# A change to a kernel

A Trainium2 kernel in raw Bass. Each change is traced through the code before it is run; then its result is given, and at the end why.

## The inputs

The reference program's inputs, by name, type and shape:

~~~text
x: float32 [32, 64, 256]
ctx_2048: float32 [32, 64, 256]
mask_BxS2_bf1: bool [32, 64]
L0_attn_wq: float32 [256, 256]
L0_attn_bq: float32 [256]
L0_attn_wk: float32 [256, 256]
L0_attn_bk: float32 [256]
L0_attn_wv: float32 [256, 256]
L0_attn_bv: float32 [256]
L0_attn_wo: float32 [256, 256]
L0_attn_bo: float32 [256]
L0_xattn_Wq: float32 [256, 256]
L0_xattn_Wk: float32 [256, 64]
L0_xattn_Wv: float32 [256, 64]
L0_xattn_Wo: float32 [256, 256]
L0_ffn_gate_w: float32 [8, 256]
L0_ffn_w_gate: float32 [8, 256, 176]
L0_ffn_w_up: float32 [8, 256, 176]
L0_ffn_w_down: float32 [8, 176, 256]
L0_ffn_shgate_w: float32 [256]
L0_ffn_shw_gate: float32 [256, 352]
L0_ffn_shw_up: float32 [256, 352]
L0_ffn_shw_down: float32 [352, 256]
~~~

## The kernel

This version passes the check below. Parts that the changes do not touch are left out, as marked.

~~~python
from contextlib import ExitStack
import numpy as np
import concourse.bass as bass
from concourse import mybir
F32 = mybir.dt.float32
U32 = mybir.dt.uint32
I32 = mybir.dt.int32
U8 = mybir.dt.uint8
BF16 = mybir.dt.bfloat16
F32R = mybir.dt.float32r
ALU = mybir.AluOpType
ACT = mybir.ActivationFunctionType
AX = mybir.AxisListType
P = 128
B, S, D = 32, 64, 256
TILES = B * S // P
KC = D // P
HEADS, DH = 16, 16
GROUPS = 4
SEQS = P // S
HALF = HEADS // 2
NE, H = 8, 176
HC = H // 2
HS = 352
HS_LAST = HS - 2 * P
ROUTE = NE + 1
SLOT_TILES = 2 * TILES + NE - 1
SPARE = SLOT_TILES * P + 2
REGION = B * S + P
ZERO_ROW = NE * REGION
ROW = D + 5
BATCHES = ((0, 12), (12, 4))
DRAIN_SHARED = 3
EARLY_SHARED = 10
PAIRS = TILES // 2
CHOICE_PARTS = {"nmx": 1, "prec": 1, "prob": NE, "is_top": NE, "top_e": 1, "sum": 1, "w_second": 1}
CHOICE_COLS = sum(CHOICE_PARTS.values())
W_GU = 0
W_DOWN = W_GU + NE * KC * 2 * H
W_SHGATE = W_DOWN + NE * 2 * D
W_SHUP = W_SHGATE + KC * HS
W_SHDOWN = W_SHUP + KC * HS
W_END = W_SHDOWN + 3 * D
FIRST_SPLIT = 1
W_PARTS = 14
WARM_UP = 7
W_PART = -(-W_END // (2 * W_PARTS)) * 2
W_ALL = W_PART * W_PARTS
STEADY = range(6, TILES - 2)
LN_EPS = 1e-5
DEN_EPS = 1e-8
BIG = float(np.finfo(np.float32).max)
def wait(eng, sem, count):
    if isinstance(count, int) and count <= 0:
        return
    eng.wait_ge(sem, count)
def has(t, ahead):
    return not isinstance(t, int) or 0 <= t + ahead < TILES
def splits(t):
    return not isinstance(t, int) or 0 <= t - FIRST_SPLIT < W_PARTS
def attention_iterations(eng, body, last, before_0, before_1):
    for t in range(-1, STEADY.start):
# ... lines 63 to 77 left out
def build(nc, a, out):
    with ExitStack() as ctx:
        def sb(name, shape, dt=F32):
            return ctx.enter_context(nc.sbuf_tensor(name, shape, dt))
        def sem(name):
            return ctx.enter_context(nc.semaphore(name))
# ... lines 84 to 137 left out
        with ExitStack() as projections:
            def sb_proj(name, shape, dt=F32):
                return projections.enter_context(nc.sbuf_tensor(name, shape, dt))
# ... lines 141 to 171 left out
        with ExitStack() as attention:
            def sb_attn(name, shape, dt=F32):
                return attention.enter_context(nc.sbuf_tensor(name, shape, dt))
# ... lines 175 to 221 left out
        xs_d = nc.dram_tensor("xs_rows", (ZERO_ROW + P, ROW), F32).ap()
        y_d = nc.dram_tensor("y_rows", (SPARE + 2 * B * S, D), F32).ap()
        ps = ctx.enter_context(nc.psum_tensor("ps", [P, 8, 512], F32))
        A0, A1, A2, A3, B0, B1, B2, B3 = range(8)
        TX, GT, UP, HT, DN, LG = 0, 1, 3, 5, 6, 7
        RANKS = (A0, LG)
        choice_of_batch = (ps[:, A2, :], choice1)
        EX, EG, EH, ED = 0, 2, 4, 6
        names = """x_first x_second x_rest w_kv b_kv w_q w_cross const_in ident_in heads_in mask_in ctx_in0 ctx_in1 w_out consts_v consts_p early_exp
            ln1_st ln1_mv ln1_ve ln1_rs ln1_done xn1T_mm xn1T_ready kv_mm q_mm k1_ready ke_ready kf_ready
            v_ready q1_ready qe_ready qf_ready kvs_mm kvs_ready numden_mm den_ready rden_ready o_ready oT_mm oT_ready
            attn_mm xbo_ready x1_ready
            ln2_st ln2_mv ln2_ve ln2_rs ln2_done xn2T_mm xn2T_ready ckv_mm q2_mm kbd_ready vbd_ready q2T_ready
            scores_mm bias_ready sc_ready smax_ready sub_ready exp_ready rsum_ready o2_ready o2T_mm
            prT_mm prT_ready pv_mm o2T_ready xo_mm x2_ready
# ... lines 237 to 246 left out
        sm = {n: sem(n) for n in names.split()}
# ... lines 248 to 252 left out
        W_OUT, W_CROSS, W_MASK, W_CONST = 2, 4, 3 + SEQS, 11
# ... lines 254 to 346 left out
        def _(pool):
            nc.gpsimd.memset(neg_half[:, :], -0.5).then_inc(sm["consts_p"], 1)
            nc.gpsimd.memset(eps[:, :], LN_EPS).then_inc(sm["consts_p"], 1)
            pool.wait_ge(sm["consts_p"], 2)
            def rstd(mv, ve, rs, mv_sem, ve_sem, rs_sem, n):
                pool.wait_ge(mv_sem, n)
                nc.gpsimd.tensor_tensor(ve, mv, eps[:, :], ALU.add).then_inc(ve_sem, 1)
                pool.wait_ge(ve_sem, n)
                nc.gpsimd.tensor_tensor(rs, ve, neg_half[:, :], ALU.pow).then_inc(rs_sem, 1)
            def rstd1(t):
                wait(pool, sm["ln1_done"], t)
                rstd(mv1[:, 1:2], st1[:, 0:1], rs1[:, :], sm["ln1_mv"], sm["ln1_ve"], sm["ln1_rs"], t + 1)
            def rstd2(t):
                wait(pool, sm["ln2_done"], t)
                rstd(mv2[:, 1:2], st2[:, 0:1], rs2[:, :], sm["ln2_mv"], sm["ln2_ve"], sm["ln2_rs"], t + 1)
            def rstd3(t):
                wait(pool, sm["ln3_rs"], t)
                rstd(mv3[:, 1:2], ve3[:, :], rs3[:, bass.ds(t, 1)], sm["ln3_mv"], sm["ln3_ve"], sm["ln3_rs"], t + 1)
                pool.wait_ge(sm["neg_mean_ready"], t + 1)
                pool.wait_ge(sm["ln3_rs"], t + 1)
                nc.gpsimd.tensor_tensor(nb3[:, bass.ds(t, 1)], neg_mean3[:, :], rs3[:, bass.ds(t, 1)], ALU.mult).then_inc(sm["ln3_nb"], 1)
            def add_bo(t):
                pool.wait_ge(sm["ln1_done"], t + 1)
                xt = x_all[:, bass.ds(t, 1), :].rearrange("p t d -> p (t d)")
                nc.gpsimd.tensor_tensor(xt, xt, bo[:, :], ALU.add).then_inc(sm["xbo_ready"], 1)
            def score_bias(t):
                wait(pool, sm["sc_ready"], t)
                ko = spread(key_off[:, bass.ds(t, 1), :], 1, HEADS)
                nc.gpsimd.tensor_tensor(bias_t[:, :].rearrange("p (h k) -> p h k", h=HEADS),
                                        alibi[:, :].rearrange("p (h k) -> p h k", h=HEADS), ko,
                                        ALU.add).then_inc(sm["bias_ready"], 1)
            def subtract_max(t):
                pool.wait_ge(sm["smax_ready"], t + 1)
                v = sc[:, :].rearrange("p (h k) -> p h k", h=HEADS)
                nc.gpsimd.tensor_tensor(v, v, spread(smax[:, :].rearrange("p (h o) -> p h o", o=1), 2, S),
                                        ALU.subtract).then_inc(sm["sub_ready"], 1)
            def split_low(c, half):
                pool.wait_ge(sm["w_hi_ready"], c + 1)
                cols = bass.ds(c * W_PART, W_PART)
                nc.gpsimd.tensor_tensor(w_lo[:, cols], w_stage[:, half, :], w_hi[:, cols].bitcast(F32),
                                        ALU.subtract).then_inc(sm["w_lo_ready"], 1)
            def row_ids():
                pool.wait_ge(sm["const_in"], 16 * W_CONST)
                nc.gpsimd.tensor_copy(x_send[:, :, D:D + 1].rearrange("p t o -> p (t o)"), out_rows[:, :]).then_inc(sm["ids_ready"], 1)
                nc.gpsimd.memset(x_send[:, :, D + 2:D + 3], 1.0).then_inc(sm["ids_ready"], 1)
            def send(t, b):
                pool.wait_ge(sm["pos_ready"], b + 1)
                pool.wait_ge(sm["fields_ready"], b + 1)
                pool.wait_ge(sm["ids_ready"], 2)
                pool.wait_ge(sm["row_ready"], t + 1)
                for r in range(2):
                    nc.gpsimd.indirect_dma_start(
                        out=xs_d[:, :], out_offset=bass.IndirectOffsetOnAxis(ap=pos[:, t, r:r + 1], axis=0),
                        in_=x_send[:, t, :], in_offset=None).then_inc(sm["sent"], 16)
            def body(t, q):
                if has(t, -2):
                    subtract_max(t - 2)
                if has(t, 0):
                    add_bo(t)
                if has(t, -1):
                    score_bias(t - 1)
                if has(t, -3):
                    rstd3(t - 3)
                if has(t, 0):
                    rstd2(t)
                if has(t, 2):
                    rstd1(t + 2)
                if splits(t):
                    split_low(t - FIRST_SPLIT, 1 - q)
            nc.gpsimd.memset(zeros[:, :], 0.0).then_inc(sm["zeros_ready"], 1)
            rstd1(0)
            def before_0():
                pool.wait_ge(sm["w_out"], 16 * W_OUT)
            def before_1():
                pool.wait_ge(sm["mask_in"], 16 * W_MASK)
                pool.wait_ge(sm["consts_v"], 11)
                row_ids()
            attention_iterations(pool, body, TILES, before_0, before_1)
            subtract_max(TILES - 2)
            score_bias(TILES - 1)
            rstd3(TILES - 3)
            send(0, 0)
            send(1, 0)
            subtract_max(TILES - 1)
            rstd3(TILES - 2)
            send(2, 0)
            send(3, 0)
            rstd3(TILES - 1)
            for b, (t0, n) in enumerate(BATCHES):
                for t in range(max(t0, 4), t0 + n):
                    send(t, b)
            def scatter_out(i, q):
                pool.wait_ge(sm["out_row_ready"], i + 1)
                pool.wait_ge(sm["e_y_ready"], i + 1)
                alone(pool, sm["pool_passed"])
                nc.gpsimd.indirect_dma_start(
                    out=y_d[:, :], out_offset=bass.IndirectOffsetOnAxis(ap=out_row[:, i:i + 1], axis=0),
                    in_=e_y[:, q, :], in_offset=None).then_inc(sm[f"ys_out{q}"], 16)
            for i in range(SLOT_TILES):
                scatter_out(i, i % 4)
            def sum_y(k):
                pool.wait_ge(sm[f"y_in{k}"], 16)
                nc.gpsimd.tensor_tensor(yg[:, k, :, 0, :], yg[:, k, :, 0, :], yg[:, k, :, 1, :], ALU.add).then_inc(sm["ysum_ready"], 1)
            for k in range(PAIRS):
                sum_y(k)
        @block.tensor
        def _(pe):
            T = nc.tensor
            def transpose_x(t):
                pe.wait_ge(sm["ln1_done"], t + 1)
                wait(pe, sm["xn2T_ready"], t - 1)
                for k in range(KC):
                    mm = T.transpose(ps[:, A0, k * P:(k + 1) * P], xn1[:, k * P:(k + 1) * P], ident[:, :])
                mm.then_inc(sm["xn1T_mm"], 1)
            def project_kv(t):
                pe.wait_ge(sm["xn1T_ready"], t + 1)
                if isinstance(t, int) and t == 0:
                    pe.wait_ge(sm["w_kv"], 16 * KC)
                for k in range(KC):
                    mm = T.matmul(ps[:, A2, :], xn1T[:, k, :], wkv[:, k, :], start=(k == 0), stop=(k == KC - 1))
                mm.then_inc(sm["kv_mm"], 1)
            def project_q(t):
                if isinstance(t, int) and t == 0:
                    pe.wait_ge(sm["w_q"], 16)
                for c in range(KC):
                    for k in range(KC):
                        mm = T.matmul(ps[:, A0, (KC + c) * P:(KC + c + 1) * P], wq[:, k, c * P:(c + 1) * P], xn1T[:, k, :],
                                      start=(k == 0), stop=(k == KC - 1))
                mm.then_inc(sm["q_mm"], 1)
            def key_value(t):
                pe.wait_ge(sm["kf_ready"], t + 1)
                pe.wait_ge(sm["v_ready"], t + 1)
                wait(pe, sm["x1_ready"], t)
                alone(pe, sm["pe_passed"])
                for s in range(SEQS):
                    rows = slice(s * S, (s + 1) * S)
                    for c in range(2):
                        for j in range(4):
                            g = c * 4 + j
                            mm = T.matmul(ps[32 * j:32 * j + 32, (A2, A1)[s], c * 33:c * 33 + 33],
                                          kf[rows, g * 32:g * 32 + 32], vo[rows, g, :], start=True, stop=True)
                mm.then_inc(sm["kvs_mm"], 1)
            def query_kv(t):
                pe.wait_ge(sm["kvs_ready"], t + 1)
                pe.wait_ge(sm["qf_ready"], t + 1)
                for c in range(2):
                    for s in range(SEQS):
                        mm = T.matmul(ps[s * S:(s + 1) * S, A1, c * (P + HALF):(c + 1) * (P + HALF)],
                                      qf[:, c, s * S:(s + 1) * S], kv_bd[:, s, c, :], start=True, stop=True)
                mm.then_inc(sm["numden_mm"], 1)
            def transpose_o(t):
                pe.wait_ge(sm["o_ready"], t + 1)
                for k in range(KC):
                    mm = T.transpose(ps[:, A1, k * P:(k + 1) * P], o[:, k * P:(k + 1) * P], ident[:, :])
                mm.then_inc(sm["oT_mm"], 1)
            def project_attn(t):
                pe.wait_ge(sm["oT_ready"], t + 1)
                for k in range(KC):
                    mm = T.matmul(ps[:, A1, 0:D], oT[:, k, :], wo[:, k, :], start=(k == 0), stop=(k == KC - 1))
                mm.then_inc(sm["attn_mm"], 1)
            def transpose_x2(t):
                pe.wait_ge(sm["q1_ready"], 2 * (t + 2 if has(t, 1) else t + 1))
                pe.wait_ge(sm["ln2_done"], t + 1)
                for k in range(KC):
                    mm = T.transpose(ps[:, A0, k * P:(k + 1) * P], xn2[:, k * P:(k + 1) * P], ident[:, :])
                mm.then_inc(sm["xn2T_mm"], 1)
            def project_ctx(t, q):
                pe.wait_ge(sm[f"ctx_in{q}"], 8 * (t - q) + 16)
                wait(pe, sm["sc_ready"], t)
                for k in range(KC):
                    T.matmul(ps[:, B2, 0:P], xwk[:, k, :], ctxT[:, q, k, :], start=(k == 0), stop=(k == KC - 1))
                for s in range(SEQS):
                    for r in range(2):
                        for k in range(KC):
                            mm = T.matmul(ps[r * S:(r + 1) * S, B2, 256 + s * S:256 + (s + 1) * S],
                                          ctxT[:, q, k, s * S:(s + 1) * S], xwv[:, k, :],
                                          start=(k == 0), stop=(k == KC - 1))
                mm.then_inc(sm["ckv_mm"], 1)
            def project_q2(t):
                pe.wait_ge(sm["xn2T_ready"], t + 1)
                wait(pe, sm["xn3T_ready"], t - 2)
                for c in range(KC):
                    for k in range(KC):
                        mm = T.matmul(ps[:, B3, c * P:(c + 1) * P], xwq[:, k, c * P:(c + 1) * P], xn2T[:, k, :],
                                      start=(k == 0), stop=(k == KC - 1))
                mm.then_inc(sm["q2_mm"], 1)
            def scores(t, c):
                if c == 0:
                    pe.wait_ge(sm["q2T_ready"], t + 1)
                    pe.wait_ge(sm["kbd_ready"], t + 1)
                    pe.wait_ge(sm["vbd_ready"], t + 1)
                    wait(pe, sm["prT_ready"], 2 * t)
                    wait(pe, sm["logits_ready"], t - 2)
                    alone(pe, sm["pe_passed"])
                for j in range(4):
                    q = slice(32 * j, 32 * j + 32)
                    for s in range(SEQS):
                        mm = T.matmul(ps[s * S:(s + 1) * S, B0 + j, c * P:(c + 1) * P],
                                      q2T[q, c, s * S:(s + 1) * S], k_bd[q, :, s * S:(s + 1) * S],
                                      start=True, stop=True)
                if c == 1:
                    mm.then_inc(sm["scores_mm"], 1)
            def transpose_probs(t):
                pe.wait_ge(sm["exp_ready"], t + 1)
                for b in range(8):
                    mm = T.transpose(ps[:, B0 + b // 4, (b % 4) * P:(b % 4 + 1) * P], sc[:, b * P:(b + 1) * P],
                                     ident[:, :])
                mm.then_inc(sm["prT_mm"], 1)
# ... lines 555 to 567 left out
            def transpose_o2(t):
                pe.wait_ge(sm["o2_ready"], t + 1)
                for k in range(KC):
                    mm = T.transpose(ps[:, A3, k * P:(k + 1) * P], o2[:, k * P:(k + 1) * P], ident[:, :])
                mm.then_inc(sm["o2T_mm"], 1)
# ... lines 573 to 577 left out
            def transpose_x3(t):
                pe.wait_ge(sm["ln3_done"], t + 1)
                pe.wait_ge(sm["sc_ready"], min(t + 3, TILES) if isinstance(t, int) else t + 3)
                for k in range(KC):
                    mm = T.transpose(ps[:, B3, k * P:(k + 1) * P], xn3[:, k * P:(k + 1) * P], ident[:, :])
                mm.then_inc(sm["xT_mm"], 1)
            def router(t):
                pe.wait_ge(sm["xn3T_ready"], t + 1)
                if isinstance(t, int):
                    wait(pe, sm["logits_ready"], t)
                pe.wait_ge(sm["vbd_ready"], min(t + 4, TILES) if isinstance(t, int) else t + 4)
                for k in range(KC):
                    mm = T.matmul(ps[:, B2, 0:ROUTE], xn3T[:, k, :], w_route[:, k, :], start=(k == 0), stop=(k == KC - 1))
                mm.then_inc(sm["route_mm"], 1)
            def ranks(b):
                t0, n = BATCHES[b]
                bank = RANKS[b]
                hots = slice(t0 * NE, (t0 + n) * NE)
                pe.wait_ge(sm["hotb_ready"], b + 1)
                for r in range(2):
                    T.matmul(ps[:, bank, 0:n * NE], before_b[:, :], hot_b[:, r, hots], start=(r == 0), stop=(r == 1))
                for r in range(2):
                    mm = T.matmul(ps[:, bank, n * NE:2 * n * NE], ones_b[:, :], hot_b[:, r, hots], start=(r == 0), stop=(r == 1))
                mm.then_inc(sm["rank_mm"], 1)
            def keep_warm(bank, n):
                for _ in range(n):
                    T.matmul(ps[:, bank, 0:D], zeros[:, 0:P], zeros[:, 0:D], start=True, stop=True)
            def fill_warm(t, n):
                if isinstance(t, int) and t < 2:
                    keep_warm(A3, n)
            def body(t, q):
                if has(t, -4):
                    transpose_x3(t - 4)
                if has(t, -1):
                    fill_warm(t, 2)
                if has(t, -1):
                    project_ctx(t - 1, 1 - q)
                if has(t, 0):
                    query_kv(t)
                if has(t, 1):
                    transpose_x(t + 1)
                if has(t, -1):
                    project_q2(t - 1)
                if has(t, 0):
                    fill_warm(t, 1)
                    transpose_o(t)
                if has(t, 1):
                    project_kv(t + 1)
                if has(t, -4):
                    router(t - 4)
                if has(t, -2):
                    transpose_probs(t - 2)
                if has(t, 0):
                    project_attn(t)
                if has(t, 1):
                    project_q(t + 1)
                if has(t, -2):
                    probs_values(t - 2, q)
                if has(t, -1):
                    scores(t - 1, 0)
                if has(t, -2):
                    transpose_o2(t - 2)
                if has(t, -1):
                    scores(t - 1, 1)
                if has(t, 1):
                    key_value(t + 1)
                fill_warm(t, 2)
                if has(t, 1) and not has(t, 0):
                    fill_warm(t, 4)
                if has(t, 0):
                    transpose_x2(t)
                if has(t, -2):
                    project_cross(t - 2)
            def before_0():
                pe.wait_ge(sm["w_out"], 16 * W_OUT)
            def before_1():
                pe.wait_ge(sm["w_cross"], 16 * W_CROSS)
                pe.wait_ge(sm["const_in"], 16 * W_CONST)
                pe.wait_ge(sm["consts_v"], 11)
            pe.wait_ge(sm["zeros_ready"], 1)
            keep_warm(B3, WARM_UP)
            pe.wait_ge(sm["ident_in"], 16)
            attention_iterations(pe, body, TILES, before_0, before_1)
            def product(out_ap, hi, lo, rows, cols, first, last):
                for lhs, rhs, st, en in ((hi, w_hi, first, False), (hi, w_lo, False, False), (lo, w_hi, False, last)):
                    mm = T.matmul(out_ap, lhs, rhs[rows, cols], start=st, stop=en)
                return mm
            def transpose_sx(t):
                pe.wait_ge(sm["row_ready"], t + 1)
                wait(pe, sm["s_xl_ready"], t)
                wait(pe, sm["s_hl_ready"], min(t, DRAIN_SHARED))
                for k in range(KC):
# ... lines 670 to 716 left out
            probs_values(14, 0)
            scores(15, 0)
            scores(15, 1)
            pe.wait_ge(sm["pos_ready"], 1)
            transpose_sh(0, 0, A0)
# ... lines 722 to 811 left out
                    pe.wait_ge(sm["pos_ready"], 2)
                if 1 <= i <= SLOT_TILES:
                    transpose_h(i - 1, 1 - p)
                if i + 2 < SLOT_TILES:
                    transpose_slots(i + 2, (i + 2) % 4)
                if i >= SLOT_TILES - 1:
                    pe.wait_ge(sm["e_xl_ready"], SLOT_TILES)
                    transpose_sx(late + 1)
                if i > SLOT_TILES:
                    transpose_sh(late - 1, (late - 1) % 2)
                if 2 <= i <= SLOT_TILES:
                    expert_down(i - 2, p, expert[i - 2])
            pe.wait_ge(sm["e_y_ready"], SLOT_TILES)
            for t in range(EARLY_SHARED + 2, TILES + 2):
                if t < TILES:
                    shared_gate_up(t, t % 2)
                if t + 1 < TILES:
                    transpose_sx(t + 1)
                if t - 1 < TILES:
                    transpose_sh(t - 1, (t - 1) % 2)
                shared_down(t - 2, t % 2)
        @block.scalar
        def _(act):
            A = nc.scalar
            def k_exp(t):
                act.wait_ge(sm["k1_ready"], t + 1)
                wait(act, sm["kf_ready"], t)
                A.activation(ke[:, :], k1[:, :], ACT.Exp, bias=minus_one[:, :]).then_inc(sm["ke_ready"], 1)
            def q_exp(t):
                act.wait_ge(sm["q_mm"], t + 1)
                if isinstance(t, int) and t == 0:
                    act.wait_ge(sm["consts_v"], 4)
                wait(act, sm["qf_ready"], t)
                for c in range(KC):
                    A.activation(q1[:, c, :], ps[:, A0, (KC + c) * P:(KC + c + 1) * P], ACT.Identity,
                                 bias=bq1[:, c:c + 1]).then_inc(sm["q1_ready"], 1)
                act.wait_ge(sm["q1_ready"], 2 * (t + 1))
                A.activation(qe[:, :, :], q1[:, :, :], ACT.Exp, bias=minus_one[:, :]).then_inc(sm["qe_ready"], 1)
            def copy_xn2T(t):
                act.wait_ge(sm["xn2T_mm"], t + 1)
                wait(act, sm["q2_mm"], t)
                A.activation(xn2T[:, :, :].rearrange("p c t -> p (c t)"), ps[:, A0, 0:D], ACT.Copy).then_inc(sm["xn2T_ready"], 1)
            def copy_prT(t):
                act.wait_ge(sm["prT_mm"], t + 1)
                wait(act, sm["pv_mm"], t)
                for b in range(2):
                    A.activation(prT[:, 4 * b:4 * b + 4, :].rearrange("p c t -> p (c t)"), ps[:, B0 + b, :],
                                 ACT.Copy).then_inc(sm["prT_ready"], 1)
            def scale_q2(t):
                act.wait_ge(sm["q2_mm"], t + 1)
                wait(act, sm["scores_mm"], t)
                A.activation(q2T[:, :, :].rearrange("p c t -> p (c t)"), ps[:, B3, 0:D], ACT.Copy,
                             scale=DH ** -0.5).then_inc(sm["q2T_ready"], 1)
            def copy_oT(t):
                act.wait_ge(sm["oT_mm"], t + 1)
                wait(act, sm["attn_mm"], t)
                A.activation(oT[:, :, :].rearrange("p c t -> p (c t)"), ps[:, A1, 0:D], ACT.Copy).then_inc(sm["oT_ready"], 1)
            def copy_o2T(t):
                act.wait_ge(sm["o2T_mm"], t + 1)
                wait(act, sm["xo_mm"], t)
                A.activation(o2T[:, :, :].rearrange("p c t -> p (c t)"), ps[:, A3, 0:D], ACT.Copy).then_inc(sm["o2T_ready"], 1)
            def copy_xn1T(t):
                act.wait_ge(sm["xn1T_mm"], t + 1)
                wait(act, sm["q_mm"], t)
                A.activation(xn1T[:, :, :].rearrange("p c t -> p (c t)"), ps[:, A0, 0:D], ACT.Copy).then_inc(sm["xn1T_ready"], 1)
            def score_exp(t):
                act.wait_ge(sm["sub_ready"], t + 1)
                A.activation(sc[:, :], sc[:, :], ACT.Exp).then_inc(sm["exp_ready"], 1)
            def split_high(c, half):
                act.wait_ge(sm[f"w_part{half}"], 8 * (c - half) + 16)
                A.activation(w_hi[:, bass.ds(c * W_PART, W_PART)], w_stage[:, half, :], ACT.Copy).then_inc(sm["w_hi_ready"], 1)
# ... lines 883 to 885 left out
            def copy_xn3T(t):
                act.wait_ge(sm["xT_mm"], t + 1)
                wait(act, sm["route_mm"], t)
                A.activation(xn3T[:, :, :].rearrange("p c t -> p (c t)"), ps[:, B3, 0:D], ACT.Copy).then_inc(sm["xn3T_ready"], 1)
            def ln3_norm(t):
                act.wait_ge(sm["ln3_nb"], t + 1)
                wait(act, sm["xT_mm"], t)
                normalise3(t, xn3[:, :]).then_inc(sm["ln3_done"], 1)
                normalise3(t, x_send[:, bass.ds(t, 1), 0:D].rearrange("p t d -> p (t d)")).then_inc(sm["row_ready"], 1)
            def route_exp(b):
                t0, n = BATCHES[b]
                act.wait_ge(sm["lgs_ready"], b + 1)
                A.activation(pe8[:, t0:t0 + n, :], lgs[:, t0:t0 + n, :], ACT.Exp).then_inc(sm["pe8_ready"], 1)
            def shared_gates(b):
                t0, n = BATCHES[b]
                T = slice(t0, t0 + n)
                act.wait_ge(sm["logits_ready"], T.stop)
                A.activation(sgt[:, T], lg[:, T, NE:NE + 1].rearrange("p t o -> p (t o)"), ACT.Tanh, scale=0.5).then_inc(sm["sgt_ready"], 1)
                act.wait_ge(sm["sgt_ready"], b + 1)
                A.activation(sg4[:, T], sgt[:, T], ACT.Identity, bias=quarter[:, :], scale=0.25).then_inc(sm["sg4_ready"], 1)
            def k_block(t):
                act.wait_ge(sm["ckv_mm"], t + 1)
                wait(act, sm["scores_mm"], t)
                for h in range(2):
                    last = A.activation(k_bd[:, h, :], ps[:, B2, 0:P], ACT.Copy,
                                        scale=row_head[:, h:h + 1])
                last.then_inc(sm["kbd_ready"], 1)
            def v_block(t, q):
                wait(act, sm["pv_mm"], t - 1)
                vv = ps[:, B2, 256:384].rearrange("p (g h e) -> p g h e", h=2, e=DH)
                for h in range(2):
                    last = A.activation(v_bd[:, q, :, h, 0:DH], vv[:, :, h, :], ACT.Copy, scale=row_half[:, h:h + 1])
                last.then_inc(sm["vbd_ready"], 1)
            def body(t, q):
                if has(t, -4):
                    copy_xn3T(t - 4)
                if has(t, 1):
                    copy_xn1T(t + 1)
                if has(t, -1):
                    k_block(t - 1)
                    v_block(t - 1, 1 - q)
                if has(t, -2):
                    score_exp(t - 2)
                if has(t, -1):
                    scale_q2(t - 1)
                if has(t, 0):
                    copy_oT(t)
                if splits(t):
                    split_high(t - FIRST_SPLIT, 1 - q)
                if has(t, 1):
                    k_exp(t + 1)
                if isinstance(t, int) and t == TILES - 1:
                    route_exp(0)
                if has(t, -2):
                    copy_prT(t - 2)
                if has(t, 1):
                    q_exp(t + 1)
                if has(t, -3):
                    ln3_norm(t - 3)
                if has(t, -2):
                    copy_o2T(t - 2)
                if has(t, 0):
                    copy_xn2T(t)
            act.dma_start(wkv[:, 0, :], a["wkv"][:, 0, :]).then_inc(sm["w_kv"], 16)
            act.dma_start(ident[:, :], a["ident"]).then_inc(sm["ident_in"], 16)
            act.dma_start(bkv[:, :], bcast(a["bkv"], 2 * D)).then_inc(sm["b_kv"], 16)
            act.dma_start(bq1[:, :], a["bq"]).then_inc(sm["b_kv"], 16)
            act.wait_ge(sm["consts_v"], 2)
            A.activation(early[:, :], minus_one[:, :], ACT.Exp).then_inc(sm["early_exp"], 1)
            def before_0():
                pass
            def before_1():
                act.wait_ge(sm["mask_in"], 16 * W_MASK)
                act.wait_ge(sm["consts_v"], 11)
            attention_iterations(act, body, TILES, before_0, before_1)
            def shared_x_high(t, p):
                act.wait_ge(sm["s_xT_mm"], t + 1)
                wait(act, sm["s_up_mm"], t - 1)
                A.activation(s_xh[:, p, :, :].rearrange("p c t -> p (c t)"), ps[:, TX, 0:D], ACT.Copy).then_inc(sm["s_xh_ready"], 1)
            def shared_tanh(t, bank):
                act.wait_ge(sm["s_gate_mm"], t + 1)
                wait(act, sm["s_gg_ready"], t)
                A.activation(s_th[:, :], ps[:, bank, 0:HS], ACT.Tanh, scale=0.5).then_inc(sm["s_th_ready"], 1)
            def sh_high(t, p, bank=HT):
                act.wait_ge(sm["hT_mm"], t + 1)
                wait(act, sm["s_down_mm"], t - 1)
                A.activation(s_hh[:, p, 0:2, :].rearrange("p c t -> p (c t)"), ps[:, bank, 0:2 * P], ACT.Copy)
                A.activation(s_hh[0:HS_LAST, p, 2, :], ps[0:HS_LAST, bank, 2 * P:3 * P], ACT.Copy).then_inc(sm["s_hh_ready"], 1)
# ... lines 974 to 985 left out
            shared_x_high(0, 0)
            k_block(15)
            v_block(15, 1)
            scale_q2(15)
            score_exp(14)
            shared_gates(0)
# ... lines 992 to 1070 left out
        def _(v):
            V = nc.vector
# ... lines 1073 to 1075 left out
            V.memset(vo[:, :, 32:33], 1.0).then_inc(sm["consts_v"], 1)
            def ln1_stats(t):
                wait(v, sm["ln1_rs"], t)
                wait(v, sm["ln1_done"], t)
                alone(v, sm["dve_passed"])
                V.bn_stats(st1[:, :], xt(t)).then_inc(sm["ln1_st"], 1)
                v.wait_ge(sm["ln1_st"], t + 1)
                alone(v, sm["dve_passed"])
                V.bn_aggr(mv1[:, :], st1[:, :]).then_inc(sm["ln1_mv"], 1)
            def ln1_norm(t):
                v.wait_ge(sm["ln1_rs"], t + 1)
                wait(v, sm["xn1T_mm"], t)
                V.tensor_scalar(xn1[:, :], xt(t), mv1[:, 0:1], rs1[:, :], ALU.subtract, ALU.mult).then_inc(sm["ln1_done"], 1)
            def k_v_bias(t):
                v.wait_ge(sm["kv_mm"], t + 1)
                wait(v, sm["kf_ready"], t)
                V.tensor_tensor(k1[:, :], ps[:, A2, 0:D], bkv[:, 0:D], ALU.add).then_inc(sm["k1_ready"], 1)
                wait(v, sm["kvs_mm"], t)
                V.tensor_tensor(vo[:, :, 0:32], ps[:, A2, D:2 * D].rearrange("p (g e) -> p g e", e=32),
                                bkv[:, D:2 * D].rearrange("p (g e) -> p g e", e=32), ALU.add).then_inc(sm["v_ready"], 1)
            def k_feature(t):
                v.wait_ge(sm["ke_ready"], t + 1)
                V.scalar_tensor_tensor(out=kf[:, :], in0=k1[:, :], scalar=1.0, in1=ke[:, :], op0=ALU.max,
                                       op1=ALU.min).then_inc(sm["kf_ready"], 1)
            def q_feature(t):
                v.wait_ge(sm["qe_ready"], t + 1)
                wait(v, sm["numden_mm"], t)
                V.scalar_tensor_tensor(out=qf[:, :, :].rearrange("p c t -> p (c t)"),
                                       in0=q1[:, :, :].rearrange("p c t -> p (c t)"), scalar=1.0,
                                       in1=qe[:, :, :].rearrange("p c t -> p (c t)"), op0=ALU.max,
                                       op1=ALU.min).then_inc(sm["qf_ready"], 1)
            def block_diagonal(t):
                v.wait_ge(sm["kvs_mm"], t + 1)
                wait(v, sm["numden_mm"], t)
                for s in range(SEQS):
                    g = ps[:, (A2, A1)[s], 0:66].rearrange("p (c o e) -> p c o e", o=1, e=33)
                    bm = spread(block_mask[:, :].rearrange("p (o j e) -> p o j e", o=1, e=32), 1, 2)
                    oh = spread(own_head[:, :].rearrange("p (o j) -> p o j", o=1), 1, 2)
                    V.tensor_tensor(kv_bd[:, s, :, 0:P].rearrange("p c (j e) -> p c j e", e=32),
                                    spread(g[:, :, :, 0:32], 2, 4), bm, ALU.mult)
                    last = V.tensor_tensor(kv_bd[:, s, :, P:P + HALF],
                                           spread(g[:, :, :, 32:33].rearrange("p c o e -> p c (o e)"), 2, HALF), oh, ALU.mult)
                last.then_inc(sm["kvs_ready"], 1)
            def divide(t):
                nd = ps[:, A1, 0:2 * (P + HALF)].rearrange("p (c n) -> p c n", c=2)
                v.wait_ge(sm["numden_mm"], t + 1)
                V.tensor_scalar(den[:, :, :], nd[:, :, P:P + HALF], DEN_EPS, None, ALU.add).then_inc(sm["den_ready"], 1)
                v.wait_ge(sm["den_ready"], t + 1)
                V.reciprocal(rden[:, :, :], den[:, :, :]).then_inc(sm["rden_ready"], 1)
                v.wait_ge(sm["rden_ready"], t + 1)
                wait(v, sm["oT_mm"], t)
                V.tensor_tensor(o[:, :].rearrange("p (c h e) -> p c h e", c=2, e=DH),
                                nd[:, :, 0:P].rearrange("p c (h e) -> p c h e", e=DH),
                                spread(rden[:, :, :].rearrange("p c (h o) -> p c h o", o=1), 3, DH),
                                ALU.mult).then_inc(sm["o_ready"], 1)
            def residual1(t):
                v.wait_ge(sm["attn_mm"], t + 1)
                v.wait_ge(sm["xbo_ready"], t + 1)
                V.tensor_tensor(xt(t), ps[:, A1, 0:D], xt(t), ALU.add).then_inc(sm["x1_ready"], 1)
            def ln2_stats(t):
                v.wait_ge(sm["x1_ready"], t + 1)
                wait(v, sm["ln2_rs"], t)
                wait(v, sm["ln2_done"], t)
                alone(v, sm["dve_passed"])
                V.bn_stats(st2[:, :], xt(t)).then_inc(sm["ln2_st"], 1)
                v.wait_ge(sm["ln2_st"], t + 1)
                alone(v, sm["dve_passed"])
                V.bn_aggr(mv2[:, :], st2[:, :]).then_inc(sm["ln2_mv"], 1)
            def ln2_norm(t):
                v.wait_ge(sm["ln2_rs"], t + 1)
                wait(v, sm["xn2T_mm"], t)
                V.tensor_scalar(xn2[:, :], xt(t), mv2[:, 0:1], rs2[:, :], ALU.subtract, ALU.mult).then_inc(sm["ln2_done"], 1)
            def score_add(t):
                v.wait_ge(sm["scores_mm"], t + 1)
                v.wait_ge(sm["bias_ready"], t + 1)
                wait(v, sm["prT_mm"], t)
                V.tensor_tensor(sc[:, :].rearrange("p (j c) -> p j c", j=4), ps[:, B0:B3 + 1, 0:256],
                                bias_t[:, :].rearrange("p (j c) -> p j c", j=4), ALU.add).then_inc(sm["sc_ready"], 1)
            def score_max(t):
                v.wait_ge(sm["sc_ready"], t + 1)
                wait(v, sm["sub_ready"], t)
                V.tensor_reduce(smax[:, :], sc[:, :].rearrange("p (h k) -> p h k", h=HEADS), AX.X,
                                ALU.max).then_inc(sm["smax_ready"], 1)
            def scale_values(t):
                nd = ps[:, A3, 0:HEADS * (DH + 1)].rearrange("p (h e) -> p h e", e=DH + 1)
                v.wait_ge(sm["pv_mm"], t + 1)
                V.reciprocal(rsum[:, :], nd[:, :, DH:DH + 1].rearrange("p h o -> p (h o)")).then_inc(sm["rsum_ready"], 1)
                v.wait_ge(sm["rsum_ready"], t + 1)
                wait(v, sm["o2T_mm"], t)
                V.tensor_tensor(o2[:, :].rearrange("p (h e) -> p h e", e=DH), nd[:, :, 0:DH],
                                spread(rsum[:, :].rearrange("p (h o) -> p h o", o=1), 2, DH), ALU.mult).then_inc(sm["o2_ready"], 1)
            def residual2(t):
                v.wait_ge(sm["xo_mm"], t + 1)
                V.tensor_tensor(xt(t), ps[:, A3, 0:D], xt(t), ALU.add).then_inc(sm["x2_ready"], 1)
            def ln3_stats(t):
                v.wait_ge(sm["x2_ready"], t + 1)
                alone(v, sm["dve_passed"])
                V.bn_stats(st3[:, :], xt(t)).then_inc(sm["ln3_st"], 1)
                v.wait_ge(sm["ln3_st"], t + 1)
                wait(v, sm["ln3_ve"], t)
                wait(v, sm["neg_mean_ready"], t)
                alone(v, sm["dve_passed"])
                V.bn_aggr(mv3[:, :], st3[:, :]).then_inc(sm["ln3_mv"], 1)
            def negate_mean3(t):
                v.wait_ge(sm["ln3_mv"], t + 1)
                wait(v, sm["ln3_nb"], t)
                V.tensor_scalar(neg_mean3[:, :], mv3[:, 0:1], -1.0, None, ALU.mult).then_inc(sm["neg_mean_ready"], 1)
            def keep_logits(t):
                v.wait_ge(sm["route_mm"], t + 1)
                V.tensor_copy(lg[:, bass.ds(t, 1), :].rearrange("p t e -> p (t e)"), ps[:, B2, 0:ROUTE]
                              ).then_inc(sm["logits_ready"], 1)
# ... lines 1187 to 1206 left out
            def route_scores(b):
                T, n = tiles_of(b)
                v.wait_ge(sm["logits_ready"], T.stop)
                chained(V.tensor_reduce(choice(b, "nmx"), lg[:, T, 0:NE], AX.X, ALU.max))
                V.tensor_tensor(lgs[:, T, :], lg[:, T, 0:NE], by_expert(choice(b, "nmx")), ALU.subtract).then_inc(sm["lgs_ready"], 1)
            def route_softmax(b):
                T, n = tiles_of(b)
                v.wait_ge(sm["pe8_ready"], b + 1)
                chained(V.tensor_reduce(psum8[:, T], pe8[:, T, :], AX.X, ALU.add))
                chained(V.reciprocal(choice(b, "prec"), psum8[:, T]))
                chained(V.tensor_tensor(choices(b, "prob"), pe8[:, T, :], by_expert(choice(b, "prec")), ALU.mult))
            def route_choose(b, r):
                T, n = tiles_of(b)
                prob, is_top, top, top_e = choices(b, "prob"), choices(b, "is_top"), tops[:, r, T], choice(b, "top_e")
                chained(V.tensor_reduce(top, prob, AX.X, ALU.max))
                chained(V.tensor_tensor(is_top, prob, by_expert(top), ALU.is_equal))
                chained(V.tensor_tensor(is_top, is_top, by_tile(rev8[:, :], n), ALU.mult))
                chained(V.tensor_reduce(top_e, is_top, AX.X, ALU.max))
                chained(V.tensor_tensor(hot[:, r, T, :], by_expert(top_e), by_tile(rev8[:, :], n), ALU.is_equal))
                if r == 0:
                    chained(V.tensor_copy(x_send[:, T, D + 4:D + 5].rearrange("p t o -> p (t o)"), top_e))
                    chained(V.scalar_tensor_tensor(out=prob, in0=hot[:, 0, T, :], scalar=-2.0, in1=prob, op0=ALU.mult, op1=ALU.add))
# ... lines 1229 to 1272 left out
                chained(V.scalar_tensor_tensor(out=jump[:, :], in0=til[:, :], scalar=float(-P), in1=region_row[:, :],
                                               op0=ALU.mult, op1=ALU.add))
            def slot_table():
                slots_x = spread(iota_slot[:, :].rearrange("p (i o) -> p i o", o=1), 2, NE)
                chained(V.tensor_tensor(ge[:, :, :], slots_x, by_tile(cum[:, :], SLOT_TILES), ALU.is_ge))
                chained(V.tensor_reduce(slot_e[:, :], ge[:, :, :], AX.X, ALU.add))
                V.tensor_scalar(slot_ei[:, :], slot_e[0:1, :], float(NE - 1), None, ALU.min).then_inc(sm["slots_ready"], 1)
                chained(V.tensor_scalar(slot_rev[:, :], slot_e[:, :], -1.0, float(NE), ALU.mult, ALU.add))
                chained(V.tensor_tensor(ge[:, :, :], ge[:, :, :], by_tile(jump[:, :], SLOT_TILES), ALU.mult))
                chained(V.tensor_reduce(row_jump[:, :], ge[:, :, :], AX.X, ALU.add))
                chained(V.scalar_tensor_tensor(out=row0[:, :], in0=iota_slot[:, :], scalar=float(P), in1=row_jump[:, :],
                                               op0=ALU.mult, op1=ALU.add))
                V.tensor_scalar(row0_i[:, :], row0[0:1, :], float(ZERO_ROW), None, ALU.min).then_inc(sm["starts_ready"], 1)
            def cross_constants():
                v.wait_ge(sm["w_cross"], 16 * W_CROSS)
                v.wait_ge(sm["mask_in"], 16 * W_MASK)
                for h in range(2):
                    V.tensor_copy(v_bd[:, :, :, h, DH:DH + 1].rearrange("p q g o -> p (q g) o"),
                                  spread(row_half[:, h:h + 1].rearrange("p (g o) -> p g o", o=1), 1, SEQS * GROUPS)
                                  ).then_inc(sm["consts_v"], 1)
                V.tensor_scalar(key_off[:, :, :], mask_u8[:, :, :], -1.0, BIG, ALU.add, ALU.mult).then_inc(sm["consts_v"], 1)
                v.wait_ge(sm["const_in"], 16 * W_CONST)
                V.tensor_copy(before_b[:, :], before[:, :]).then_inc(sm["consts_v"], 1)
                V.memset(ones_b[:, :], 1.0).then_inc(sm["consts_v"], 1)
                V.memset(ones8[:, :], 1.0).then_inc(sm["consts_v"], 1)
                V.memset(quarter[:, :], 0.25).then_inc(sm["consts_v"], 1)
                v.wait_ge(sm["consts_v"], 11)
            def body(t, q):
                if has(t, 0):
                    divide(t)
                if has(t, -3):
                    residual2(t - 3)
                    ln3_stats(t - 3)
                if has(t, 1):
                    k_v_bias(t + 1)
                    k_feature(t + 1)
                if has(t, -3):
                    negate_mean3(t - 3)
                if has(t, -4):
                    keep_logits(t - 4)
                routed = isinstance(t, int) and t == TILES - 1
                if routed:
                    route_scores(0)
                if has(t, 0):
                    residual1(t)
                    ln2_stats(t)
                if has(t, -2):
                    scale_values(t - 2)
                if routed:
                    route_softmax(0)
                if has(t, 0):
                    ln2_norm(t)
                if routed:
                    route_choose(0, 0)
                if has(t, 1):
                    q_feature(t + 1)
                if has(t, 2):
                    ln1_stats(t + 2)
                if has(t, -1):
                    score_add(t - 1)
                if has(t, 1):
                    block_diagonal(t + 1)
                if has(t, -1):
                    score_max(t - 1)
                if has(t, 2):
                    ln1_norm(t + 2)
                if isinstance(t, int) and t == 0:
                    cross_constants()
            v.wait_ge(sm["x_first"], 16)
            ln1_stats(0)
            ln1_norm(0)
            v.wait_ge(sm["b_kv"], 32)
            V.tensor_scalar(bkv[:, 0:D], bkv[:, 0:D], 1.0, None, ALU.add).then_inc(sm["consts_v"], 1)
            V.tensor_scalar(bq1[:, :], bq1[:, :], 1.0, None, ALU.add).then_inc(sm["consts_v"], 1)
            v.wait_ge(sm["heads_in"], 32)
            v.wait_ge(sm["consts_v"], 4)
            v.wait_ge(sm["x_second"], 16)
            def before_0():
                pass
            def before_1():
                v.wait_ge(sm["x_rest"], 16)
            attention_iterations(v, body, TILES, before_0, before_1)
            def shared_x_low(t, p):
                v.wait_ge(sm["s_xh_ready"], t + 1)
                V.tensor_tensor(s_xl[:, p, :, :].rearrange("p c t -> p (c t)"), ps[:, TX, 0:D],
                                s_xh[:, p, :, :].rearrange("p c t -> p (c t)").bitcast(F32), ALU.subtract).then_inc(sm["s_xl_ready"], 1)
            def shared_h(t, p, gate, up):
                v.wait_ge(sm["s_th_ready"], t + 1)
                V.scalar_tensor_tensor(out=s_gg[:, :], in0=s_th[:, :], scalar=1.0, in1=ps[:, gate, 0:HS],
                                       op0=ALU.add, op1=ALU.mult).then_inc(sm["s_gg_ready"], 1)
                v.wait_ge(sm["s_gg_ready"], t + 1)
                v.wait_ge(sm["s_up_mm"], t + 1)
                wait(v, sm["hT_mm"], t - 1)
                V.scalar_tensor_tensor(out=s_h[:, p, :], in0=s_gg[:, :], scalar=sg4[:, bass.ds(t, 1)], in1=ps[:, up, 0:HS],
# ... lines 1367 to 1390 left out
            route_weights(0)
            negate_mean3(13)
            keep_logits(12)
            route_rows(0)
            scale_values(14)
            v.wait_ge(sm["sg4_ready"], 1)
            shared_h(0, 0, A1, A2)
            score_add(15)
            score_max(15)
            sh_low(0, 0, A0)
            residual2(14)
            ln3_stats(14)
            residual3(0, A1)
            shared_x_low(1, 1)
            negate_mean3(14)
            keep_logits(13)
            shared_h(1, 1, A1, A2)
# ... lines 1408 to 1411 left out
            ln3_stats(15)
            negate_mean3(15)
            residual3(1, A1)
            shared_x_low(2, 0)
# ... lines 1416 to 1421 left out
            shared(3)
            route_softmax(1)
            route_choose(1, 0)
            shared(4)
# ... lines 1426 to 1517 left out
def kernel(**inputs):
# ... lines 1519 to 1522 left out
    def chunks(w, c=KC):
        return np.ascontiguousarray(w.reshape(c, w.shape[0] // c, w.shape[1]).transpose(1, 0, 2))
# ... lines 1525 to 1541 left out
    arrays = {
# ... lines 1543 to 1552 left out
        "rev8": np.tile(NE - np.arange(NE, dtype=np.float32), (P, 1)),
        **{f"not_first{b}": np.tile((np.arange(NE * (n + 1)) % (n + 1) > 0).astype(np.float32), (P, 1))
           for b, (_, n) in enumerate(BATCHES)},
        "base": np.tile(np.arange(NE, dtype=np.float32) * REGION, (P, 1)),
        "base_tile": np.tile(np.arange(NE, dtype=np.float32) * (REGION // P), (P, 1)),
        "region_row": np.tile(np.array([REGION] * (NE - 1) + [ZERO_ROW], np.float32), (P, 1)),
        "iota_slot": np.tile(np.arange(SLOT_TILES, dtype=np.float32), (P, 1)),
# ... lines 1560 to 1571 left out
    for name, arr in arrays.items():
        feeds[f"in_{name}_dram"] = arr
        args[name] = nc.dram_tensor(f"in_{name}_dram", arr.shape, _mybir.dt.from_np(arr.dtype), kind="ExternalInput").ap()
    out = nc.dram_tensor("out_0_dram", (B, S, D), F32, kind="ExternalOutput").ap()
# ... lines 1576 to 1579 left out
~~~

## The check

Each version is built for the chip and then run in the instruction-level simulator with its race detector on. The run must end, and the outputs must be finite and agree with the reference within bounds. A version can fail by a data race, a semaphore race, a deadlock, NaN or inf, wrong values, a read of memory that it has not written, or a refusal by the build. The simulator fills memory that was never written with NaN and refuses most reads of bytes that still belong to an earlier tile.

## Change 1, to the kernel above

~~~diff
--- before.py
+++ after.py
@@ -403,15 +403,16 @@
                     subtract_max(t - 2)
                 if has(t, 0):
                     add_bo(t)
+                if has(t, 2):
+                    rstd1(t + 2)
                 if has(t, -1):
                     score_bias(t - 1)
                 if has(t, -3):
                     rstd3(t - 3)
                 if has(t, 0):
                     rstd2(t)
-                if has(t, 2):
-                    rstd1(t + 2)
                 if splits(t):
+                    pool.wait_ge(sm["ln2_done"], t + 1)
                     split_low(t - FIRST_SPLIT, 1 - q)
             nc.gpsimd.memset(zeros[:, :], 0.0).then_inc(sm["zeros_ready"], 1)
             rstd1(0)
@@ -455,6 +456,7 @@
             def transpose_x(t):
                 pe.wait_ge(sm["ln1_done"], t + 1)
                 wait(pe, sm["xn2T_ready"], t - 1)
+                wait(pe, sm["q1_ready"], 2 * t)
                 for k in range(KC):
                     mm = T.transpose(ps[:, A0, k * P:(k + 1) * P], xn1[:, k * P:(k + 1) * P], ident[:, :])
                 mm.then_inc(sm["xn1T_mm"], 1)
@@ -610,35 +612,33 @@
                     transpose_x3(t - 4)
                 if has(t, -1):
                     fill_warm(t, 2)
-                if has(t, -1):
                     project_ctx(t - 1, 1 - q)
-                if has(t, 0):
-                    query_kv(t)
                 if has(t, 1):
                     transpose_x(t + 1)
                 if has(t, -1):
                     project_q2(t - 1)
                 if has(t, 0):
+                    query_kv(t)
+                if has(t, 1):
+                    project_kv(t + 1)
+                if has(t, 0):
                     fill_warm(t, 1)
                     transpose_o(t)
                 if has(t, 1):
-                    project_kv(t + 1)
+                    project_q(t + 1)
+                if has(t, -2):
+                    transpose_probs(t - 2)
                 if has(t, -4):
                     router(t - 4)
-                if has(t, -2):
-                    transpose_probs(t - 2)
                 if has(t, 0):
                     project_attn(t)
-                if has(t, 1):
-                    project_q(t + 1)
                 if has(t, -2):
                     probs_values(t - 2, q)
                 if has(t, -1):
                     scores(t - 1, 0)
+                    scores(t - 1, 1)
                 if has(t, -2):
                     transpose_o2(t - 2)
-                if has(t, -1):
-                    scores(t - 1, 1)
                 if has(t, 1):
                     key_value(t + 1)
                 fill_warm(t, 2)
@@ -837,7 +837,7 @@
                 act.wait_ge(sm["k1_ready"], t + 1)
                 wait(act, sm["kf_ready"], t)
                 A.activation(ke[:, :], k1[:, :], ACT.Exp, bias=minus_one[:, :]).then_inc(sm["ke_ready"], 1)
-            def q_exp(t):
+            def q_bias(t):
                 act.wait_ge(sm["q_mm"], t + 1)
                 if isinstance(t, int) and t == 0:
                     act.wait_ge(sm["consts_v"], 4)
@@ -845,6 +845,7 @@
                 for c in range(KC):
                     A.activation(q1[:, c, :], ps[:, A0, (KC + c) * P:(KC + c + 1) * P], ACT.Identity,
                                  bias=bq1[:, c:c + 1]).then_inc(sm["q1_ready"], 1)
+            def q_exp(t):
                 act.wait_ge(sm["q1_ready"], 2 * (t + 1))
                 A.activation(qe[:, :, :], q1[:, :, :], ACT.Exp, bias=minus_one[:, :]).then_inc(sm["qe_ready"], 1)
             def copy_xn2T(t):
@@ -919,21 +920,20 @@
             def body(t, q):
                 if has(t, -4):
                     copy_xn3T(t - 4)
+                if has(t, -1):
+                    k_block(t - 1)
                 if has(t, 1):
                     copy_xn1T(t + 1)
                 if has(t, -1):
-                    k_block(t - 1)
                     v_block(t - 1, 1 - q)
+                    scale_q2(t - 1)
                 if has(t, -2):
                     score_exp(t - 2)
-                if has(t, -1):
-                    scale_q2(t - 1)
                 if has(t, 0):
                     copy_oT(t)
-                if splits(t):
-                    split_high(t - FIRST_SPLIT, 1 - q)
                 if has(t, 1):
                     k_exp(t + 1)
+                    q_bias(t + 1)
                 if isinstance(t, int) and t == TILES - 1:
                     route_exp(0)
                 if has(t, -2):
@@ -942,6 +942,8 @@
                     q_exp(t + 1)
                 if has(t, -3):
                     ln3_norm(t - 3)
+                if splits(t):
+                    split_high(t - FIRST_SPLIT, 1 - q)
                 if has(t, -2):
                     copy_o2T(t - 2)
                 if has(t, 0):
@@ -1298,44 +1300,41 @@
                 V.memset(quarter[:, :], 0.25).then_inc(sm["consts_v"], 1)
                 v.wait_ge(sm["consts_v"], 11)
             def body(t, q):
+                if has(t, 2):
+                    ln1_stats(t + 2)
                 if has(t, 0):
                     divide(t)
                 if has(t, -3):
                     residual2(t - 3)
                     ln3_stats(t - 3)
+                    negate_mean3(t - 3)
                 if has(t, 1):
                     k_v_bias(t + 1)
                     k_feature(t + 1)
-                if has(t, -3):
-                    negate_mean3(t - 3)
+                if has(t, 2):
+                    ln1_norm(t + 2)
                 if has(t, -4):
                     keep_logits(t - 4)
                 routed = isinstance(t, int) and t == TILES - 1
                 if routed:
                     route_scores(0)
+                    route_softmax(0)
                 if has(t, 0):
                     residual1(t)
                     ln2_stats(t)
+                if has(t, 1):
+                    q_feature(t + 1)
                 if has(t, -2):
                     scale_values(t - 2)
-                if routed:
-                    route_softmax(0)
                 if has(t, 0):
                     ln2_norm(t)
+                if has(t, -1):
+                    score_add(t - 1)
+                    score_max(t - 1)
+                if has(t, 1):
+                    block_diagonal(t + 1)
                 if routed:
                     route_choose(0, 0)
-                if has(t, 1):
-                    q_feature(t + 1)
-                if has(t, 2):
-                    ln1_stats(t + 2)
-                if has(t, -1):
-                    score_add(t - 1)
-                if has(t, 1):
-                    block_diagonal(t + 1)
-                if has(t, -1):
-                    score_max(t - 1)
-                if has(t, 2):
-                    ln1_norm(t + 2)
                 if isinstance(t, int) and t == 0:
                     cross_constants()
             v.wait_ge(sm["x_first"], 16)
~~~

### Trace

1. The hunks, in order.
- Pool `body`: `rstd1(t + 2)` moves above `score_bias`; a wait on `ln2_done` ≥ t+1 precedes `split_low` (`w_lo`, `w_stage`).
- PE `transpose_x`: new wait `q1_ready` ≥ 2t (bank A0).
- PE `body`: `query_kv` goes after `transpose_x` and `project_q2`; `project_kv` and `project_q` come earlier; `router` follows `transpose_probs`; both `scores` halves precede `transpose_o2` (A0–A3, B0–B3).
- ACT: `q_exp` becomes `q_bias` plus `q_exp`, with `copy_prT` between.
- ACT `body`: `k_block` first, `scale_q2` earlier, `split_high` after `ln3_norm`.
- DVE `body`: `ln1_stats` first, `ln1_norm` after `k_feature`, `negate_mean3` earlier, `q_feature` before `scale_values`, `score_add`/`score_max` before `block_diagonal`, routing moved.

2. Does `transpose_x(t+1)` overwrite A0 while ACT still reads it? Formerly `query_kv(t)`, with its `qf_ready` wait, stood ahead of it. Now `wait(pe, sm["q1_ready"], 2 * t)` gives ≥ 2(t+1): body -1 has count 0 and skips; body 0 needs 2, both halves of `q_bias(0)`; body 6 needs 14; body 14 needs 30. `xn2T_ready` ≥ t covers `copy_xn2T(t-1)`. A0's later writer, `transpose_x2(t)`, needs `2 * (t + 2)` where `has(t, 1)` holds. Both readers are covered.

3. Does `project_kv(t+1)` hit A2 while `block_diagonal(t)` reads it? `query_kv(t)` still precedes it on PE and waits `kvs_ready` ≥ t+1, incremented by the last read. `key_value(t+1)` then waits `v_ready` ≥ t+2 and `x1_ready` ≥ t+1, which free A2 and A1. Within A1, `o_ready` and `oT_ready` separate `divide`, `transpose_o`, `copy_oT` and `project_attn`.

4. Banks B0–B3. `project_ctx(t-1)` needs `sc_ready` ≥ t-1. `router(t-4)` needs `vbd_ready` ≥ t, so `k_block(t-1)` and `v_block(t-1)` are past B2. `scores(t-1,0)` needs `logits_ready` ≥ t-3, `prT_ready` ≥ 2(t-1), `kbd_ready`, `vbd_ready` and `q2T_ready` ≥ t. `project_q2(t-1)` needs `xn3T_ready` ≥ t-3. `score_add(t-1)` comes after `scores_mm`. The order of the two score halves relative to `transpose_o2` leaves A3 untouched. `fill_warm` writes A3 only at t < 2, before the first values of tile 0 in body 2.

5. Do the moved DVE writes overrun SBUF readers? `ln1_stats(t+2)` waits `ln1_rs` ≥ t+2 and `ln1_done` ≥ t+2, so `st1` and `mv1` are free. `ln1_norm(t+2)` waits `xn1T_mm` ≥ t+2. `score_add(t-1)` waits `prT_mm` ≥ t-1 before refilling `sc`. `block_diagonal(t+1)` waits `numden_mm` ≥ t+1. `negate_mean3` keeps `ln3_mv` and `ln3_nb`. Nothing is exposed.

6. Did the split of `q_exp` drop a wait? `wait(act, sm["qf_ready"], t)` stays in `q_bias`, ahead of both the `q1` and `qe` writes on ACT; `q_exp` waits `q1_ready` ≥ 2(t+1). The definition of `q_bias` also retains `q_mm` and, for t = 0, `consts_v` 4. These keep read-after-write and write-after-read ordered.

7. Can the queues form a cycle? DVE `ln1_norm(t+2)` now precedes `ln2_stats(t)`; Pool must therefore do `rstd1(t+2)` before `rstd2(t)`, and it does. Its predecessors `subtract_max(t-2)` and `add_bo(t)` need only earlier bodies. DVE `q_feature(t+1)` needs ACT past `copy_prT(t-2)`, hence PE `transpose_probs`, whose chain is `score_exp` and Pool's first operation. PE reaches it after `transpose_o(t)`, needing DVE `divide(t)`, already earlier. DVE `keep_logits(t-4)` needs `router`, which needs only these and ACT's early copies.

8. Body 15: DVE blocks in `route_softmax(0)` before `residual1(15)`. ACT reaches `route_exp(0)` after `copy_oT(15)`; PE `transpose_o(15)` needs `o_ready` 16 from `divide(15)`. `router(11)` needs `vbd_ready` 15, from body 15's `v_block(14)`. No link returns to `residual1`. `route_choose` still follows the softmax.

9. Pool's new wait: splits run t = 1..14, and each has `ln2_norm(t)`, whose `rstd2(t)` precedes the wait on Pool. That norm also stands behind `scale_values(t-2)`, which needs `probs_values(t-2)`, not the split. `split_high` waits `w_part` DMAs; `ln3_norm(t-3)` before it needs `rstd3(t-3)`, earlier on Pool. The staging loads (`next_weights`), `probs_values`, `alone` and `attention_iterations` are not printed; the PE order of `alone` calls, scores then `key_value`, is unchanged, while on DVE ln1 now precedes ln3.

10. Body -1: `rstd1(1)` answers `ln1_stats(1)`; PE runs `transpose_x(0)`, `project_kv(0)`, `project_q(0)`, `key_value(0)` without needing absent tiles. This starts cleanly.

11. No fault was met. The riskiest access is the early `transpose_x` into A0, closed by `wait(pe, sm["q1_ready"], 2 * t)`. What remains uncertain is the unprinted staging and `alone` code. The forecast is a pass.

Verdict before the run: it passes the check (chance of passing: 85 in 100).

### Result

The version passed the check. It also gave the right result on a Trainium2 chip.

## Why change 1 passed

A near version failed with a data race:

~~~text
PsumBankConflict: PSUM bank conflict (core 0): PE WRITE(ps) and the earlier Activation READ(ps) both use PSUM bank 0, partitions 0-31, and nothing orders them: the earlier instruction is Activation instruction #9 and engine PE is only synchronized with Activation instructions through #7.
Prior Instruction I-6227 : ACT Activation out=[dt.float32@q1_set+128:[[256, 128], [1, 128]]] in=[dt.float32@ps_set+384:[[4096, 128], [1, 128]], dt.float32@bq1_set+1:[[2, 128], [1, 1]], 1, 0] func=ActivationFunctionType.Identity  update:S[q1_ready]++1
[cut]
~~~

From that version to this one:

~~~diff
--- before.py
+++ after.py
@@ -457,4 +457,5 @@
                 pe.wait_ge(sm["ln1_done"], t + 1)
                 wait(pe, sm["xn2T_ready"], t - 1)
+                wait(pe, sm["q1_ready"], 2 * t)
                 for k in range(KC):
                     mm = T.transpose(ps[:, A0, k * P:(k + 1) * P], xn1[:, k * P:(k + 1) * P], ident[:, :])
~~~

The easiest place to break was PSUM bank A0. The bias activation for `q1` reads A0 columns 256 to 511; `transpose_x(t + 1)` writes columns 0 to 255. The columns are disjoint, yet the Trainium skill's PSUM page keeps engines apart by bank and 32-partition quadrant, and the simulator's message applies that rule.

In the passing kernel `query_kv(t)` stood ahead of `transpose_x(t + 1)` on PE. Its wait on `qf_ready` reached DVE's `q_feature(t)`, which waits on `qe_ready`, after both bias reads. A second cover was the transpose's own wait on `ln1_done`, since DVE ran `ln1_norm(t + 1)` after `q_feature(t)`. Change 1 issues the transpose ahead of `query_kv` and `ln1_norm` ahead of `q_feature`, so both covers are gone. The added `wait(pe, sm["q1_ready"], 2 * t)` restores the order: `transpose_x(1)` needs 2, the two bias reads of tile 0.

The near version lacks only that line. Its message names an ACT Identity read at `ps_set+384` into `q1_set+128`, which is the c = 1 bias read of A0, with PE ordered only through Activation #7. The pair is likely tile 0's bias read and `transpose_x(1)`: `key_value(0)` waits on `kf_ready`, which orders PE after `k_exp(0)`, and no further. The PE write is not named by tile.

The trace in hindsight. The forecast was right. Step 2 decided it: it saw that `query_kv(t)` and its `qf_ready` wait no longer come first, and closed the gap with the `q1_ready` wait. Its counts recompute: 0 in body -1, 2 in body 0, 14 in body 6, 30 in body 14.

Step 1 is loose in one place: on ACT `k_block` moves ahead of `copy_xn1T`, but `copy_xn3T` still stands first.

Step 9 left `next_weights`, `probs_values`, `alone` and `attention_iterations` open, since their lines are not printed; the simulator pass settles, for this version, that they bring no race or deadlock there. The correct chip run is a separate fact given with the result.

To carry over. When a matmul or transpose is moved ahead of an instruction on the same queue, list the waits that instruction carried and check every other engine's access to the same PSUM bank and quadrant, disjoint columns included.
